# A change to a kernel

A Trainium2 kernel in raw Bass. Each change is traced through the code before it is run; then its result is given, and at the end why.

## The inputs

From the reference program:

~~~python
kernel_name = 'mk_prb_d4_jaxref_r8_6cdce6'
~~~

The reference program's inputs, by name, type and shape:

~~~text
L0_attn_x: float32 [2, 512, 256]
L0_attn_q_kernel: float32 [256, 256]
L0_attn_k_kernel: float32 [256, 64]
L0_attn_v_kernel: float32 [256, 64]
L0_attn_out_kernel: float32 [256, 256]
L0_ffn_router_w: float32 [256, 8]
L0_ffn_w1: float32 [8, 256, 512]
L0_ffn_v1: float32 [8, 256, 512]
L0_ffn_w2: float32 [8, 512, 256]
L1_attn_wq: float32 [256, 256]
L1_attn_bq: float32 [256]
L1_attn_wk: float32 [256, 256]
L1_attn_bk: float32 [256]
L1_attn_wv: float32 [256, 256]
L1_attn_bv: float32 [256]
L1_attn_wo: float32 [256, 256]
L1_attn_bo: float32 [256]
L1_ffn_SU_ug: float32 [256]
L1_ffn_SU_dp: float32 [1024]
L1_ffn_Wscale_ug: float32 [2048]
L1_ffn_Wscale_dp: float32 [256]
L1_ffn_W_up: float32 [1024, 256]
L1_ffn_W_gate: float32 [1024, 256]
L1_ffn_W_down: float32 [256, 1024]
L2_attn_Wq: float32 [256, 256]
L2_attn_bq: float32 [256]
L2_attn_Wk: float32 [256, 256]
L2_attn_bk: float32 [256]
L2_attn_Wv: float32 [256, 256]
L2_attn_bv: float32 [256]
L2_attn_Wo: float32 [256, 256]
L2_attn_bo: float32 [256]
L2_ffn_Wg: float32 [8, 256]
L2_ffn_W1: float32 [8, 128, 256]
L2_ffn_W2: float32 [8, 256, 128]
L2_ffn_W3: float32 [8, 128, 256]
L2_ffn_bias: float32 [8]
L3_attn_W_qkvz: float32 [256, 12288]
L3_attn_W_ba: float32 [256, 64]
L3_attn_conv_kernel: float32 [4, 1, 8192]
L3_attn_A_log: float32 [32]
L3_attn_dt_bias: float32 [32]
L3_attn_norm_weight: float32 [128]
L3_attn_W_out: float32 [4096, 256]
L3_ffn_lut: float32 [16]
L3_ffn_gate_idx: int32 [688, 256]
L3_ffn_up_idx: int32 [688, 256]
L3_ffn_down_idx: int32 [256, 688]
~~~

## The kernel

This version passes the check below. Parts that the changes do not touch are left out, as marked.

~~~python
from contextlib import ExitStack
import numpy as np
import concourse.bass as bass
from concourse import mybir
F32 = mybir.dt.float32
I32 = mybir.dt.int32
U32 = mybir.dt.uint32
ALU = mybir.AluOpType
ACT = mybir.ActivationFunctionType
AX = mybir.AxisListType
P = 128
B, T, C = 2, 512, 256
# ... lines 13 to 15 left out
NH, HD = 16, 16
HP = 32
HG = P // HP
NG = NH // HG
BANK = 512
class Stage:
    stale = []
    def __init__(self, nc, name):
        self.nc, self.name, self.ctx, self.sem_ctx, self.sems = nc, name, ExitStack(), ExitStack(), []
# ... lines 25 to 37 left out
    def buf(self, name, shape, dtype=F32):
        return self.ctx.enter_context(self.nc.sbuf_tensor(f"{self.name}_{name}", shape, dtype))
    def sem(self, name):
        self.sems.append(self.sem_ctx.enter_context(self.nc.semaphore(f"{self.name}_{name}")))
        return self.sems[-1]
def layer_norm(nc, name, ps, x, xn, mean_of, ident, ahead=None):
    with Stage(nc, name) as s:
# ... lines 45 to 52 left out
        with nc.Block() as block:
# ... lines 54 to 100 left out
            def _(act):
# ... lines 102 to 108 left out
                for b in range(B):
                    of = slice(b * ST, (b + 1) * ST)
                    act.wait_ge(var_ready, b + 1)
                    act.activation(rstd[:, of], ps[:, B + b, of], ACT.Sqrt,
                                   bias=eps[:, 0:1]).then_inc(std_ready, 1)
# ... lines 114 to 118 left out
    def __init__(self, s, d, weights, first, entries, buf=None):
        self.weights, self.first, self.d = weights, first, d
        buf = buf or s.buf
# ... lines 122 to 151 left out
        self.bias = s.buf("expert_bias", [P, E_ALL])
# ... lines 153 to 336 left out
def rope_and_experts(nc, whole, ps, d, x, xn, ident, looked_up):
    with Stage(nc, "a0") as s:
# ... lines 339 to 341 left out
        XS = 4
# ... lines 343 to 412 left out
        with nc.Block() as block:
# ... lines 414 to 457 left out
            def _(pe):
# ... lines 459 to 541 left out
                def gate(i, e):
                    pe.wait_ge(xt_ready, i + 1)
                    if i < E_ALL:
                        pe.wait_ge(w_loaded[i], 3 * 16)
                    if i >= 2:
                        pe.wait_ge(silu_ready, i - 1)
                    up(i, e, 0, H1, h_psum)
# ... lines 549 to 646 left out
            def _(act):
                def take_std(r):
# ... lines 649 to 651 left out
                    act.activation(rstd[:, r, :], ps[:, RMS_BANK[r], 0:ST], ACT.Sqrt, bias=eps[:, 0:1],
                                   scale=1.0 / C).then_inc(std_ready, 1)
                for t in range(NT):
                    kind, b, g = tile(t)
                    act.wait_ge(proj_ready, t + 1)
                    act.activation(qk[:, b * NG + g, kind, :], ps[:, t % 3, :], ACT.Copy).then_inc(raw_ready, 1)
# ... lines 658 to 667 left out
                for n in range(HG * GROUPS):
# ... lines 669 to 671 left out
                    act.activation(probs[:, n % PROBS, :], ps[:, score_bank[n], :], ACT.Exp,
                                   scale=HD ** -0.5).then_inc(probs_ready, 1)
                def take_x(i):
# ... lines 675 to 677 left out
                    act.activation(xt[:, i % 2, :, :].rearrange("p k t -> p (k t)"),
                                   ps[:, XT, 0:C], ACT.Copy).then_inc(xt_ready, 1)
# ... lines 680 to 684 left out
                def take_gated(i):
# ... lines 686 to 688 left out
                    act.activation(gt[:, i % 2, :, :].rearrange("p f t -> p (f t)"), ps[:, GT, :],
                                   ACT.Copy).then_inc(gt_ready, 1)
                def take_y(i):
# ... lines 692 to 694 left out
                    act.activation(y[:, i % 2, :], ps[:, Y + i % 2, 0:C], ACT.Copy,
                                   scale=xs[:, i % XS, C:C + 1]).then_inc(y_ready, 1)
# ... lines 697 to 707 left out
            def _(pool):
# ... lines 709 to 717 left out
                def turn_by_cos(t):
# ... lines 719 to 722 left out
                    pool.tensor_tensor(by_cos[:, t % 2, :], qk[:, b * NG + g, kind, :],
                                       turned[:, 0, t // NG, :], ALU.mult).then_inc(cos_done, 1)
# ... lines 725 to 745 left out
            def _(dve):
# ... lines 747 to 763 left out
                def turn_tables(r):
# ... lines 765 to 767 left out
                    for c in range(2):
                        dve.tensor_tensor(turned[:, c, r, :], rope[:, c, :], ps[:, RMS_BANK[r], :],
                                          ALU.mult).then_inc(turned_ready, 1)
                def turn_by_sin(t):
# ... lines 772 to 776 left out
                    dve.tensor_tensor(by_sin[:, t % 2, :], ps[:, SWAP_BANK + t % 2, :],
                                      turned[:, 1, t // NG, :], ALU.mult).then_inc(sin_done, 1)
# ... lines 779 to 794 left out
                def weigh_heads(i):
# ... lines 796 to 798 left out
                    dve.tensor_tensor(heads[:, i, :], mixed[:, i % 2, :], recip[:, i % 2, :],
                                      ALU.mult).then_inc(heads_ready, 1)
# ... lines 801 to 804 left out
                def gate(i):
                    dve.wait_ge(up_psum, i + 1)
                    dve.wait_ge(silu_ready, i + 1)
                    if i >= 2:
                        dve.wait_ge(gt_psum, i - 1)
                    dve.tensor_tensor(gated[:, i % 2, :], act_h[:, i % 2, :], ps[:, H3 + i % 2, :],
                                      ALU.mult).then_inc(gated_ready, 1)
# ... lines 812 to 832 left out
def alibi_attention(nc, ps, d, x, xn, norm, then):
    with Stage(nc, "a1") as s:
# ... lines 835 to 885 left out
        with nc.Block() as block:
# ... lines 887 to 1022 left out
            def _(act):
                def take_q(i):
                    act.wait_ge(q_psum, i + 1)
                    act.activation(q_all[:, i, :], ps[:, Q_BANK, :], ACT.Identity,
                                   bias=side[:, i % NG:i % NG + 1]).then_inc(q_ready, 1)
                def take_k(i):
                    act.wait_ge(k_psum, i + 1)
                    act.activation(k_all[:, i, :], ps[:, K_BANK, :], ACT.Identity,
                                   bias=bk[:, i % NG:i % NG + 1]).then_inc(k_taken, 1)
                def take_top(i):
# ... lines 1033 to 1035 left out
                    act.activation(top_rows[:, i % 2, :], ps[:, Q_BANK, :], ACT.Copy).then_inc(top_taken, 1)
                def take_v(t):
# ... lines 1038 to 1040 left out
                    act.activation(values[:, 2 * t:2 * t + 2, :, 0:HD],
                                   ps[:, K_BANK, :].rearrange("p (t h e) -> p t h e", t=2, h=NH),
                                   ACT.Copy).then_inc(v_taken, 1)
# ... lines 1044 to 1055 left out
                def copy_mixed(i):
# ... lines 1057 to 1059 left out
                    act.activation(mixed[:, i % 2, :], ps[:, Q_BANK + i % 2, :], ACT.Copy).then_inc(mixed_ready, 1)
                for n in range(ALL_UNITS):
# ... lines 1062 to 1065 left out
                    act.activation(probs[:, n % RING, :, 0:(ST - kt) * P], ps[:, banks(ALL_UNITS + n), 0:(ST - kt) * P],
                                   ACT.Exp, scale=HD ** -0.5).then_inc(probs_ready, 1)
# ... lines 1068 to 1071 left out
            def _(pool):
# ... lines 1073 to 1098 left out
                for i in range(NI):
                    pool.wait_ge(mixed_ready, i + 1)
                    pool.wait_ge(recip_ready, ST * (i + 1))
                    pool.tensor_tensor(heads[:, i, :], mixed[:, i % 2, :], recip[:, i % 2, :],
                                       ALU.mult).then_inc(heads_ready, 1)
# ... lines 1104 to 1148 left out
def linear_and_experts(nc, whole, ps, d, x, xn, ident, norm):
    with Stage(nc, "a2") as s:
        w = s.buf("w", [P, 3, KC, C])
        wo, bias, bo = s.buf("wo", [P, KC, C]), s.buf("bias", [P, 3, KC]), s.buf("bo", [P, KC])
# ... lines 1153 to 1156 left out
        def load(sp):
            route.load_first(sp)
            sp.dma_start(w[:, :, :, :], d["a2_w"].rearrange("q (k p) n -> p q k n", p=P)).then_inc(loaded, 16)
            sp.dma_start(bias[:, :, :], d["a2_bias"]).then_inc(loaded, 16)
# ... lines 1161 to 1194 left out
        with nc.Block() as block:
# ... lines 1196 to 1312 left out
            def _(act):
# ... lines 1314 to 1318 left out
                for t in range(NT):
# ... lines 1320 to 1322 left out
                    if kind == 2:
                        act.activation(val[:, m * B + b, :], at, ACT.Identity,
                                       bias=bias[:, kind, m:m + 1]).then_inc(val_ready, 1)
                        continue
                    act.activation(expo[:, n, :], at, ACT.Exp, bias=bias[:, kind, m:m + 1]).then_inc(exp_ready, 1)
                    act.activation(relu[:, n, :], at, ACT.Relu, bias=bias[:, kind, m:m + 1]).then_inc(relu_ready, 1)
                    n += 1
                def take_x(i):
# ... lines 1331 to 1333 left out
                    act.activation(xt[:, i % DEEP, :, :].rearrange("p k t -> p (k t)"), ps[:, XT[i % 2], 0:C],
                                   ACT.Copy).then_inc(xt_ready, 1)
# ... lines 1336 to 1340 left out
                def take_y(i):
# ... lines 1342 to 1344 left out
                    act.activation(y[:, i % YS, :], ps[:, Y[i % 2], 0:C], ACT.Copy,
                                   scale=xs[:, i, C:C + 1]).then_inc(y_ready, 1)
# ... lines 1347 to 1365 left out
            def _(dve):
# ... lines 1367 to 1378 left out
                for n in range(KC * B):
                    dve.wait_ge(phi_ready, n + 1)
                    dve.wait_ge(val_ready, n + 1)
                    dve.tensor_tensor(val[:, n, :], expo[:, n, :], val[:, n, :], ALU.mult).then_inc(kv_ready, 1)
                for n in range(KC * B):
                    dve.wait_ge(kv_ready, n + 1)
                    dve.tensor_tensor_scan(total[:, n, :], ones[:, :], val[:, n, :], 0.0,
                                           ALU.mult, ALU.add).then_inc(total_ready, 1)
                for n in range(KC * B):
                    phi(KC * B + n)
                for b in range(B):
                    for m in range(KC):
# ... lines 1391 to 1393 left out
                        dve.scalar_tensor_tensor(total[:, n, :], expo[:, KC * B + n, :], HD ** -0.5,
                                                 total[:, n, :], ALU.mult, ALU.mult).then_inc(ctx_ready, 1)
# ... lines 1396 to 1401 left out
                def gate(i):
                    dve.wait_ge(silu_ready, i + 1)
                    if i >= DEEP:
                        dve.wait_ge(gt_psum, i - DEEP + 1)
                    dve.tensor_tensor(gated[:, i % DEEP, :], act_h[:, i % 2, :], ps[:, H[i % 2], FF:2 * FF],
                                      ALU.mult).then_inc(gated_ready, 1)
# ... lines 1408 to 1434 left out
        self.gate, self.up = s.buf("w_gate", [P, KC, self.INTER]), s.buf("w_up", [P, KC, self.INTER])
# ... lines 1436 to 1460 left out
def hadamard_layer(nc, s, ps, d, x, xn, looked_up, weights):
# ... lines 1462 to 1478 left out
    with nc.Block() as block:
# ... lines 1480 to 1520 left out
        def _(act):
            for q in range(4):
                act.wait_ge(w_psum, q + 1)
                act.activation(w_down[:, 2 * q:2 * q + 2, :].rearrange("p f n -> p (f n)"), ps[:, 4 + q, :],
                               ACT.Copy, scale=1.0 / 32).then_inc(w_ready, 1)
            for n in range(KC * B):
                act.wait_ge(xh_psum, n + 1)
                act.activation(xh[:, n // B, n % B * T:(n % B + 1) * T], ps[:, n, :], ACT.Copy,
                               scale=1.0 / 16).then_inc(xh_ready, 1)
            act.wait_ge(small, 6 * 16)
            for t in range(TILES):
                act.wait_ge(up_ready, t + 1)
                act.activation(act_h[:, t % 2, :], ps[:, t % 2, :], ACT.Silu,
                               scale=sc_gate[:, t // B:t // B + 1]).then_inc(silu_ready, 1)
        @block.vector
        def _(dve):
            dve.wait_ge(small, 6 * 16)
            dve.tensor_tensor(sc_both[:, :], sc_up[:, :], su_dp[:, :], ALU.mult).then_inc(both_ready, 1)
            for k in range(KC):
                dve.tensor_scalar(signed[:, k, :], xn[:, k, :], su_ug[:, k:k + 1], None,
                                  ALU.mult).then_inc(signed_ready, 1)
# ... lines 1542 to 1546 left out
            for t in range(TILES):
# ... lines 1548 to 1551 left out
                dve.scalar_tensor_tensor(gated[:, t % 4, :], ps[:, 2 + t % 2, :], sc_both[:, f:f + 1],
                                         act_h[:, t % 2, :], ALU.mult, ALU.mult).then_inc(gated_ready, 1)
                for n in (2 * t, 2 * t + 1):
                    look.unit(dve, n, n, LUT // 2 + n // 4)
            for b in range(B):
                dve.wait_ge(down_done, TILES - B + b + 1)
                for m in range(KC):
                    part = x[:, m, b * T:(b + 1) * T]
                    dve.scalar_tensor_tensor(part, ps[:, 4 + b * KC + m, :], sc_dp[:, m:m + 1], part,
                                             ALU.mult, ALU.add).then_inc(added, 1)
KH, VPK = 16, 2
VH = KH * VPK
TAPS = 4
CH = T // P
PR = B * VPK
def delta_and_looked_up(nc, ps, d, x, xn, norm, looked_up):
    K_G, K_NBETA, K_BETA, K_NEG, K_LEFT, K_END, K_GC = range(7)
# ... lines 1569 to 1571 left out
    F_TILES = WF * B
    W = CH * KH
    SB = 16
# ... lines 1575 to 1580 stand in the diff
    g_dram = nc.dram_tensor("a3_g_dram", (TT * VH, P), F32).ap()
    with Stage(nc, "a3") as s:
        w_ba, dt_bias, a_log = s.buf("w_ba", [P, KC, 2 * VH]), s.buf("dt_bias", [P, VH]), s.buf("a_log", [P, VH])
# ... lines 1584 to 1592 left out
        w_qkv, w_z = s.buf("w_qkv", [P, KC, 4 * P]), s.buf("w_z", [P, KC, VPK * P])
        w_out = s.buf("w_out", [P, VPK, C])
# ... lines 1595 to 1620 left out
        zs = s.buf("zs", [P, 2, TT, VPK * P])
        low, decay, grown = (s.buf(n, [P, PR, P]) for n in ("low", "decay", "grown"))
        gc_turned, gc_rows = s.buf("gc_turned", [P, 2, P]), s.buf("gc_rows", [P, 2, PR, P])
        v0, v0_off = s.buf("v0", [P, 3, PR, P]), s.buf("v0_off", [P, 3, PR, HP])
# ... lines 1625 to 1631 stand in the diff
        xf, sq, xnorm, out_t = (s.buf(n, [P, PR, P]) for n in ("xf", "sq", "xnorm", "out_t"))
        sums, var, rstd = s.buf("sums", [P, PR]), s.buf("var", [P, PR]), s.buf("rstd", [P, PR])
        act_h = [of[:, :, :].rearrange("p r t -> p (r t)") for of in (sq, out_t)]
# ... lines 1635 to 1638 left out
        def sems(*names):
            return [s.sem(n) for n in names]
        (filled,) = sems("filled")
        (filled_raw, cleared) = sems("filled_raw", "cleared")
        (ba_ready, g_act, g_step, sums_ready, gates_ready) = sems(
            "ba_ready", "g_act", "g_step", "sums_ready", "gates_ready")
        (proj_ready, raw_ready, conv_step, conv_ready, qkv_ready, z_ready, zs_ready) = sems(
            "proj_ready", "raw_ready", "conv_step", "conv_ready", "qkv_ready", "z_ready", "zs_ready")
        (kq_ready, vrow_psum, krow_psum, low_ready, decay_ready, grown_ready) = sems(
            "kq_ready", "vrow_psum", "krow_psum", "low_ready", "decay_ready", "grown_ready")
        (gc_psum, gc_turned_ready, gc_stored) = sems("gc_psum", "gc_turned_ready", "gc_stored")
        gc_loaded = sems("gc_loaded0", "gc_loaded1")
        (at_ready, v0_ready, qg_ready, vrow_ready, krow_ready) = sems(
            "at_ready", "v0_ready", "qg_ready", "vrow_ready", "krow_ready")
        (v0_stored, off_loaded, l_loaded, sub_step, sub_done, t_stored, t_loaded, widened) = sems(
            "v0_stored", "off_loaded", "l_loaded", "sub_step", "sub_done", "t_stored", "t_loaded", "widened")
        (wa_psum, wa_ready, a_psum, za_ready, tb_ready, wb_psum, wb_ready, b_psum) = sems(
            "wa_psum", "wa_ready", "a_psum", "za_ready", "tb_ready", "wb_psum", "wb_ready", "b_psum")
        (zh_ready, th_ready, wc_psum, wc_ready, c_psum, inv_ready) = sems(
            "zh_ready", "th_ready", "wc_psum", "wc_ready", "c_psum", "inv_ready")
        (ks_psum, rest_ready, x_psum, vnew_ready, o_psum, ds_psum, state_ready) = sems(
            "ks_psum", "rest_ready", "x_psum", "vnew_ready", "o_psum", "ds_psum", "state_ready")
# ... lines 1661 to 1666 stand in the diff
        SMALL = 13
        BG, BK, BT, BO, BW, BZ, BH, BR = range(8)
        PROJ = (BW, BZ, BH)
# ... lines 1670 to 1676 left out
        def bank(n):
            return ps[:, n, :].rearrange("p (r t) -> p r t", r=PR)
        def narrow(n):
            return ps[:, n, 0:PR * HP].rearrange("p (r t) -> p r t", r=PR)
        def upper(n):
            return ps[:, n, PR * P // 2:].rearrange("p (r t) -> p r t", r=PR)
        def lower(n):
            return ps[:, n, 0:PR * P // 2].rearrange("p (r t) -> p r t", r=PR)
        def gate(kind, w, r):
            tt, vh = r // VPK * CH + w % CH, w // CH * VPK + r % VPK
            return gates[:, kind * TT + tt, vh:vh + 1]
# ... lines 1688 to 1706 left out
        with nc.Block() as block:
            @block.sync
            def _(sp):
                def load_gates(w):
# ... lines 1711 to 1714 left out
                    rows = g_dram.rearrange("(b c n) t -> c b n t", b=B, c=CH)[c, :, VPK * h:VPK * (h + 1), :]
                    sp.dma_start(gc_rows[:, w % 2, :, :].rearrange("p (b v) t -> p b v t", b=B),
                                 rows.partition_broadcast(P)).then_inc(gc_loaded[w % 2], 16)
                def spread(w):
                    sp.wait_ge(v0_ready, PR * (w + 1))
                    sp.dma_start(v_dram[w % 2, 0:P * PR * P].rearrange("(p r c) -> p r c", p=P, r=PR),
                                 v0[:, w % 3, :, :]).then_inc(v0_stored, 16)
                    if w >= 1:
                        sp.wait_ge(off_loaded, 64 * w)
                    for k in range(4):
                        of = slice(k * HP, k * HP + SB)
                        sp.dma_start(v0_off[of, w % 3, :, SB:],
                                     v0[of, w % 3, :, k * HP + SB:(k + 1) * HP]).then_inc(off_loaded, 16)
# ... lines 1728 to 1782 left out
            def _(pe):
# ... lines 1784 to 1801 left out
                def part(w, n):
# ... lines 1803 to 1805 left out
                    if n % 2 == 0:
                        at = bg_parts.index(parts[n])
                        if at:
# ... lines 1809 to 1814 stand in the diff
                    g, t = parts[n]
                    if t < 8:
                        project(g, t, (BG, BK)[n % 2])
                    else:
                        project_z(g, t - 8, (BG, BK)[n % 2])
                def make_scores(w):
                    before = parts_of(w - 3)
                    if before:
# ... lines 1823 to 1828 stand in the diff
                    for b in range(B):
                        mm = pe.matmul(bank(BK)[:, 2 * b:2 * b + 2, :], chunk(w, 1, b),
                                       qkv[:, w // CH % 2, 0:2, b, w % CH * P:(w % CH + 1) * P],
                                       start=True, stop=True)
                    mm.then_inc(kq_ready, 1)
                def turn_values(w):
# ... lines 1835 to 1838 left out
                    for r in range(PR):
                        mm = pe.transpose(bank(BT)[:, r, :], chunk(w, 2 + r % VPK, r // VPK), ident[:, :])
# ... lines 1841 to 1846 left out
                def join_a(w):
# ... lines 1848 to 1851 left out
                    for r in range(PR):
                        for q in Q4:
                            mm = pe.matmul(narrow(BW)[q, r, :], v0_off[q, w % 3, r, :], t_wide[q, 1, r, :],
                                           start=True, stop=True)
                    mm.then_inc(wa_psum, 1)
                def close_a(w):
                    pe.wait_ge(wa_ready, w + 1)
# ... lines 1859 to 1864 stand in the diff
                    for r in range(PR):
                        for k in range(3):
                            q, at_col = Q4[k], Q4[k % 2]
                            mm = pe.matmul(lower(BH)[q, r, at_col], t_wide[q, 0, r, :], wa[q, r, :],
                                           start=True, stop=True)
                    mm.then_inc(a_psum, 1)
                def join_b(w):
                    pe.wait_ge(tb_ready, w + 1)
                    for r in range(PR):
                        for k in (0, 2):
                            mm = pe.matmul(narrow(BW)[Q4[k + 1], r, :], v0[Q4[k], w % 3, r, Q4[k + 1]],
                                           tb[Q4[k], r, :], start=True, stop=True)
                    mm.then_inc(wb_psum, 1)
                def close_b(w):
                    pe.wait_ge(wb_ready, w + 1)
                    pe.wait_ge(za_ready, w + 1)
                    for r in range(PR):
                        for k in (0, 2):
                            pe.matmul(bank(BZ)[Q4[k], r, Q4[k + 1]], wb[Q4[k + 1], r, :], za[Q4[k + 1], r, :],
                                      start=True, stop=True)
                        mm = pe.matmul(lower(BH)[Q4[1], r, Q4[0]], za[Q4[1], r, :], wb[Q4[1], r, :],
                                       start=True, stop=True)
# ... lines 1887 to 1901 stand in the diff
                    if w >= 2:
                        pe.wait_ge(ot_ready, w - 1)
# ... lines 1904 to 1906 left out
                    for b in range(B):
                        mm = pe.matmul(bank(BR)[:, VPK * b:VPK * (b + 1), :], chunk(w, 1, b),
                                       state[:, VPK * b:VPK * (b + 1), :], start=True, stop=True)
                    mm.then_inc(ks_psum, 1)
                def solve(w):
                    if w % CH == 0:
# ... lines 1913 to 1918 stand in the diff
                        mm = pe.matmul(bank(BR)[:, r, :], inv[:, w % 2, r, :], right, start=True, stop=True)
                    mm.then_inc(x_psum, 1)
# ... lines 1921 to 1953 left out
                def project_out(w):
# ... lines 1955 to 1961 left out
                    for m in range(KC):
                        for v in range(VPK):
                            mm = pe.matmul(bank(BO)[:, B * m:B * (m + 1), :], w_out[:, v, m * P:(m + 1) * P],
                                           out_t[:, v::VPK, :], start=v == 0, stop=v == VPK - 1)
# ... lines 1966 to 2096 left out
            def _(act):
                def copy_raw(g, t, of):
# ... lines 2099 to 2102 left out
                    act.activation(raw[:, mt, b, TAPS - 1:], ps[:, of, :], ACT.Copy).then_inc(raw_ready, 1)
# ... lines 2104 to 2111 left out
                def part(w, n):
                    parts = parts_of(w)
                    if n < len(parts):
                        g, t = parts[n]
                        if t < 8:
# ... lines 2117 to 2122 stand in the diff
                def grow(w):
                    act.wait_ge(gc_loaded[w % 2], 16 * (w // 2 + 1))
                    if w >= 1:
                        act.wait_ge(qg_ready, w)
                    act.activation(grown[:, :, :], gc_rows[:, w % 2, :, :], ACT.Exp).then_inc(grown_ready, 1)
                def make_values(w):
                    act.wait_ge(vrow_psum, w + 1)
                    act.activation(v_row[:, w % 4, :, :], bank(BT), ACT.Copy).then_inc(vrow_ready, 1)
                def make_keys(w):
                    act.wait_ge(krow_psum, w + 1)
                    for r in range(PR):
                        act.activation(k_row[:, w % 4, r, :], bank(BT)[:, r // VPK, :], ACT.Copy,
                                       scale=gate(K_LEFT, w, r)).then_inc(krow_ready, 1)
                def copy_tb(w):
                    act.wait_ge(a_psum, w + 1)
                    act.activation(tb[0:3 * HP, :, :], lower(BH)[0:3 * HP, :, 0:HP], ACT.Copy).then_inc(tb_ready, 1)
                def copy_wb(w):
                    act.wait_ge(wb_psum, w + 1)
# ... lines 2141 to 2153 stand in the diff
                        act.activation(v_new[:, r, :], bank(BR)[:, r, :], ACT.Copy,
                                       scale=gate(K_BETA, w, r)).then_inc(vnew_ready, 1)
                def square(w):
# ... lines 2157 to 2162 left out
                def copy_out(w):
# ... lines 2164 to 2166 left out
                    act.activation(out_t[:, :, :], bank(BR), ACT.Copy, scale=nw[:, 0:1]).then_inc(ot_ready, 1)
# ... lines 2168 to 2173 left out
                act.activation(a_log[:, :], a_log[:, :], ACT.Exp).then_inc(g_act, 1)
# ... lines 2175 to 2177 left out
                act.activation(z_b[:, :, :], z_b[:, :, :], ACT.Exp, scale=-1.0).then_inc(g_act, 1)
                act.wait_ge(g_act, 3)
                act.activation(z_b[:, :, :], z_b[:, :, :], ACT.Ln, bias=1.0).then_inc(g_act, 1)
# ... lines 2181 to 2183 left out
                for kind, n in ((K_LEFT, 5), (K_NEG, 6), (K_END, 7)):
                    act.activation(gates[:, kind * TT:(kind + 1) * TT, :],
                                   gates[:, kind * TT:(kind + 1) * TT, :], ACT.Exp).then_inc(g_act, 1)
# ... lines 2187 to 2189 left out
                silu(0, 0)
                for t in range(5, 8):
                    copy_raw(0, t, PROJ[t % 3])
# ... lines 2193 to 2198 stand in the diff
                silu(0, 2)
                f_silu(2)
                silu(0, 3)
                make_values(0)
                for n in range(3):
# ... lines 2204 to 2209 stand in the diff
                make_values(1)
                for n in range(3):
                    part(-1, n)
# ... lines 2213 to 2215 left out
                    silu_z(0, n, PROJ[n % 3])
                for t in range(WF, F_TILES):
                    f_silu(t)
# ... lines 2219 to 2224 stand in the diff
                        new_values(w - 1)
                    part(w, 0)
                    if made(w):
# ... lines 2228 to 2239 left out
                    if made(w - 1):
                        square(w - 1)
                    if silus:
# ... lines 2243 to 2255 stand in the diff
            @block.gpsimd
            def _(pool):
# ... lines 2258 to 2265 left out
                def normed(w):
# ... lines 2267 to 2269 left out
                    pool.tensor_tensor(xnorm[:, :, :], xf[:, :, :],
                                       rstd[:, :].unsqueeze(2).broadcast_to([P, PR, P]), ALU.mult
                                       ).then_inc(xnorm_ready, 1)
                def substitute(w):
# ... lines 2274 to 2282 left out
                    for j in range(1, SB - 1):
                        n = SB - 1 - j
                        pool.wait_ge(sub_step, steps * w + 2 * j)
                        pool.tensor_tensor(term[:, 0:j, j + 1:], z[:, 0:j, j:j + 1].broadcast_to([HP, j, n]),
                                           rows[:, j:j + 1, j + 1:].broadcast_to([HP, j, n]),
                                           ALU.mult).then_inc(sub_step, 1)
# ... lines 2289 to 2301 left out
            def _(dve):
                def convolve(g, i, j):
# ... lines 2304 to 2306 left out
                    if j == 0:
# ... lines 2308 to 2310 left out
                        dve.tensor_scalar(to, rows, tap, None, ALU.mult).then_inc(conv_step, 1)
                        return
                    dve.wait_ge(conv_step, 12 * g + 3 * i + j)
                    dve.scalar_tensor_tensor(to, rows, tap, to, ALU.mult,
# ... lines 2315 to 2320 left out
                def make_low(w):
                    dve.wait_ge(gc_loaded[w % 2], 16 * (w // 2 + 1))
                    if w >= 1:
                        dve.wait_ge(decay_ready, w)
                    for r in range(PR):
                        dve.scalar_tensor_tensor(low[:, r, :], gc_rows[:, w % 2, r, :], gate(K_GC, w, r), floor[:, :],
                                                 ALU.subtract, ALU.min).then_inc(low_ready, 1)
                def make_at(w):
                    dve.wait_ge(kq_ready, w + 1)
                    dve.wait_ge(decay_ready, w + 1)
                    dve.tensor_tensor(
                        at[:, w % 4, :, :].rearrange("p (b v) t -> p b v t", b=B),
                        bank(BK)[:, 0::2, :].unsqueeze(2).broadcast_to([P, B, VPK, P]),
                        decay[:, :, :].rearrange("p (b v) t -> p b v t", b=B), ALU.mult).then_inc(at_ready, 1)
                def make_v0(w):
                    dve.wait_ge(kq_ready, w + 1)
                    dve.wait_ge(decay_ready, w + 1)
# ... lines 2338 to 2343 stand in the diff
                        qg[:, w % 4, :, :].rearrange("p (b v) t -> p b v t", b=B),
                        qkv[:, w // CH % 2, 0, :, w % CH * P:(w % CH + 1) * P].unsqueeze(2).broadcast_to(
                            [P, B, VPK, P]),
                        grown[:, :, :].rearrange("p (b v) t -> p b v t", b=B), ALU.mult).then_inc(qg_ready, 1)
                def widen(w):
                    dve.wait_ge(t_loaded, 16 * (w + 1))
                    dve.tensor_tensor(t_wide[:, :, :, :].rearrange("p k r (h c) -> p (k r) h c", h=2),
                                      t_narrow[:, :, :, :].rearrange("p k r c -> p (k r) c").unsqueeze(2).broadcast_to(
                                          [P, 2 * PR, 2, SB]),
                                      side[:, :, :].unsqueeze(1).broadcast_to([P, 2 * PR, 2, SB]),
                                      ALU.mult).then_inc(widened, 1)
                def close_wa(w):
                    dve.wait_ge(wa_psum, w + 1)
                    dve.tensor_tensor(wa[:, :, :], narrow(BW), ident32[:, :].unsqueeze(1).broadcast_to([P, PR, HP]),
                                      ALU.add).then_inc(wa_ready, 1)
                def copy_za(w):
                    dve.wait_ge(a_psum, w + 1)
                    for k in (1, 3):
                        cp = dve.tensor_copy(za[Q4[k], :, :], bank(BZ)[Q4[k], :, Q4[k]])
# ... lines 2363 to 2369 stand in the diff
                    dve.wait_ge(ks_psum, grown_before(w))
                    dve.wait_ge(vrow_ready, w + 1)
                    for r in range(PR):
                        dve.scalar_tensor_tensor(rest[:, r, :], bank(BR)[:, r, :], gate(K_NEG, w, r),
                                                 v_row[:, w % 4, r, :], ALU.mult, ALU.add).then_inc(rest_ready, 1)
                def gated(w):
# ... lines 2376 to 2381 left out
                    dve.scalar_tensor_tensor(xf[:, :, :].rearrange("p (b v) t -> p b (v t)", b=B),
                                             bank(BO).rearrange("p (b v) t -> p b (v t)", b=B), float(P) ** -0.5,
                                             zs[:, w // CH % 2, w % CH::CH, :], ALU.mult, ALU.mult).then_inc(xf_ready, 1)
                def carry(w):
# ... lines 2386 to 2391 left out
                    for r in range(PR):
                        dve.scalar_tensor_tensor(state[:, r, :], state[:, r, :], gate(K_END, w, r),
                                                 bank(BR)[:, r, :], ALU.mult, ALU.add).then_inc(state_ready, 1)
                def reduce(w):
# ... lines 2396 to 2398 left out
                    dve.tensor_scalar(var[:, :], sums[:, :], 1.0 / P, 1e-6, ALU.mult, ALU.add).then_inc(var_ready, 1)
# ... lines 2400 to 2405 left out
                def f_mul(t):
# ... lines 2407 to 2411 left out
                    dve.tensor_tensor(f_gated[t % 4][0:rows, :], act_h[t % 2][0:rows, :],
                                      ps[0:rows, f_bank(t, 1), :], ALU.mult).then_inc(gated_ready, 1)
# ... lines 2414 to 2417 left out
                        dve.tensor_tensor(to, to, ps[:, F_OUT[m], :], ALU.add).then_inc(f_added, 1)
                def kind(k):
# ... lines 2420 to 2426 stand in the diff
                dve.tensor_tensor(z_a[:, :, :], ba[:, :, VH:], dt_bias[:, :].unsqueeze(1).broadcast_to([P, TT, VH]),
                                  ALU.add).then_inc(g_step, 1)
                dve.wait_ge(g_act, 1)
                dve.tensor_scalar(a_log[:, :], a_log[:, :], -1.0, None, ALU.mult).then_inc(g_step, 1)
# ... lines 2431 to 2434 left out
                dve.tensor_tensor(kind(K_G), z_b[:, :, :], a_log[:, :].unsqueeze(1).broadcast_to([P, TT, VH]),
                                  ALU.mult).then_inc(g_step, 1)
# ... lines 2437 to 2441 left out
                dve.tensor_copy(kind(K_GC), gc).then_inc(g_step, 1)
# ... lines 2443 to 2445 left out
                dve.tensor_tensor(kind(K_LEFT), total, kind(K_GC), ALU.subtract).then_inc(g_step, 1)
# ... lines 2447 to 2454 left out
                dve.tensor_scalar(kind(K_NBETA), kind(K_BETA), -1.0, None, ALU.mult).then_inc(g_step, 1)
                dve.wait_ge(g_step, 7)
                dve.tensor_scalar(kind(K_NEG), kind(K_NEG), -1.0, None, ALU.mult).then_inc(gates_ready, 1)
                dve.wait_ge(gates_ready, 1)
                f_mul(0)
                make_low(0)
# ... lines 2461 to 2466 stand in the diff
                    convolve(0, 3, j)
                f_mul(2)
                make_qg(0)
                make_low(1)
                conv(-2, 0)
                f_mul(3)
# ... lines 2473 to 2478 stand in the diff
                conv(-1, 0)
                f_mul(5)
# ... lines 2481 to 2486 left out
                for n in (BZ, BH):
                    dve.memset(ps[:, n, :], 0.0).then_inc(cleared, 1)
                f_add(1)
                for w in range(W + 2):
# ... lines 2491 to 2495 left out
                    if made(w + 2):
                        make_v0(w + 2)
# ... lines 2498 to 2503 stand in the diff
                    if made(w + 2):
                        make_qg(w + 2)
# ... lines 2506 to 2537 left out
def _constants():
# ... lines 2539 to 2541 left out
    inv = (f(1.0) / (f(10000.0) ** frac)).astype(f)
    ang = np.arange(T, dtype=f)[:, None] * inv[None, :]
# ... lines 2544 to 2638 left out
        ps = s.ctx.enter_context(nc.psum_tensor("ps", [P, 8, BANK], F32))
# ... lines 2640 to 2673 left out
~~~

## The check

Each version is built for the chip and then run in the instruction-level simulator with its race detector on. The run must end, and the outputs must be finite and agree with the reference within bounds. A version can fail by a data race, a semaphore race, a deadlock, NaN or inf, wrong values, a read of memory that it has not written, or a refusal by the build. The simulator fills memory that was never written with NaN and refuses most reads of bytes that still belong to an earlier tile.

## Change 1, to the kernel above

~~~diff
--- before.py
+++ after.py
@@ -1575,6 +1575,7 @@
     NB = P // SB
     Q4 = [slice(k * HP, (k + 1) * HP) for k in range(4)]
     FIRST, SECOND = slice(0, P // 2), slice(P // 2, P)
+    NEAR, FAR = VPK, PR - VPK
     PITCH = SB * PR * P + SB
     v_dram = nc.dram_tensor("a3_v_dram", (2, NB * PITCH), F32).ap()
     t_dram = nc.dram_tensor("a3_t_dram", (2, P, 2, PR, SB), F32).ap()
@@ -1625,7 +1626,9 @@
         l16, z16, term = s.buf("l16", [HP, 2, SB * SB]), s.buf("z16", [HP, 2, 2, SB * SB]), s.buf("term", [HP, SB, SB])
         t_narrow, t_wide = s.buf("t_narrow", [P, 2, PR, SB]), s.buf("t_wide", [P, 2, PR, HP])
         wa, wb, za, tb = (s.buf(n, [P, PR, HP]) for n in ("wa", "wb", "za", "tb"))
-        wc, z_half, t_half = (s.buf(n, [P, PR, P // 2]) for n in ("wc", "z_half", "t_half"))
+        t_half = s.buf("t_half", [P, PR, P // 2])
+        wc = s.buf("wc", [P, NEAR, P // 2])
+        decay_far, v_far = s.buf("decay_far", [P, FAR, P // 2]), s.buf("v_far", [P, 3, FAR, P // 2])
         inv = s.buf("inv", [P, 2, PR, P])
         at, qg, v_row, k_row = (s.buf(n, [P, 4, PR, P]) for n in ("at", "qg", "v_row", "k_row"))
         state, rest, v_new = (s.buf(n, [P, PR, P]) for n in ("state", "rest", "v_new"))
@@ -1661,6 +1664,7 @@
         (xf_ready, sq_ready, var_ready, rstd_ready, xnorm_ready, ot_psum, ot_ready, y_psum, added) = sems(
             "xf_ready", "sq_ready", "var_ready", "rstd_ready", "xnorm_ready", "ot_psum",
             "ot_ready", "y_psum", "added")
+        (decay_far_ready, far_ready, t_far_ready) = sems("decay_far_ready", "far_ready", "t_far_ready")
         (stored,) = sems("stored")
         (up_ready, silu_ready, gated_ready, down_done, f_added) = sems(
             "f_up_ready", "f_silu_ready", "f_gated_ready", "f_down_done", "f_added")
@@ -1809,6 +1813,7 @@
                             wait_part(pe, bg_parts[at - 1])
                     elif n == 1:
                         pe.wait_ge(v0_ready, PR * (w + 3))
+                        pe.wait_ge(far_ready, w + 3)
                         pe.wait_ge(at_ready, w + 3)
                     else:
                         wait_part(pe, parts[n - 2])
@@ -1823,6 +1828,7 @@
                         wait_part(pe, before[len(before) // 2 * 2 - 1])
                     elif w >= 1:
                         pe.wait_ge(v0_ready, PR * w)
+                        pe.wait_ge(far_ready, w)
                         pe.wait_ge(at_ready, w)
                     if w % CH == 0:
                         pe.wait_ge(qkv_ready, 4 * (w // CH) + 4 if w else 2)
@@ -1859,6 +1865,7 @@
                     if w >= 1:
                         pe.wait_ge(inv_ready, w)
                         pe.wait_ge(th_ready, w)
+                        pe.wait_ge(t_far_ready, FAR * w)
                     for r in range(PR):
                         for q in Q4:
                             pe.matmul(bank(BZ)[q, r, q], wa[q, r, :], t_wide[q, 0, r, :], start=True, stop=True)
@@ -1887,15 +1894,21 @@
                     mm.then_inc(b_psum, 1)
                 def join_c(w):
                     pe.wait_ge(th_ready, w + 1)
-                    for r in range(PR):
-                        mm = pe.matmul(upper(BW)[SECOND, r, :], v0[FIRST, w % 3, r, SECOND], t_half[FIRST, r, :],
-                                       start=True, stop=True)
+                    pe.wait_ge(zh_ready, w + 1)
+                    pe.wait_ge(far_ready, w + 1)
+                    for r in range(NEAR):
+                        pe.matmul(upper(BW)[SECOND, r, :], v0[FIRST, w % 3, r, SECOND], t_half[FIRST, r, :],
+                                  start=True, stop=True)
+                        mm = pe.matmul(upper(BW)[FIRST, r, :], v_far[SECOND, w % 3, r, :],
+                                       inv[SECOND, w % 2, NEAR + r, SECOND], start=True, stop=True)
                     mm.then_inc(wc_psum, 1)
                 def close_c(w):
                     pe.wait_ge(wc_ready, w + 1)
-                    pe.wait_ge(zh_ready, w + 1)
-                    for r in range(PR):
-                        mm = pe.matmul(bank(BZ)[FIRST, r, SECOND], wc[SECOND, r, :], z_half[SECOND, r, :],
+                    pe.wait_ge(t_far_ready, FAR * (w + 1))
+                    for r in range(NEAR):
+                        pe.matmul(bank(BZ)[FIRST, r, SECOND], wc[SECOND, r, :],
+                                  inv[SECOND, w % 2, r, SECOND], start=True, stop=True)
+                        mm = pe.matmul(upper(BH)[FIRST, r, :], t_half[FIRST, NEAR + r, :], wc[FIRST, r, :],
                                        start=True, stop=True)
                     mm.then_inc(c_psum, 1)
                 def recall(w):
@@ -1913,6 +1926,7 @@
                         pe.wait_ge(vrow_ready, w + 1)
                     else:
                         pe.wait_ge(rest_ready, PR * grown_before(w))
+                    pe.wait_ge(zh_ready, w + 1)
                     pe.wait_ge(inv_ready, w + 1)
                     for r in range(PR):
                         right = v_row[:, w % 4, r, :] if w % CH == 0 else rest[:, r, :]
@@ -2117,6 +2131,13 @@
                             copy_raw(g, t, (BG, BK)[n % 2])
                         else:
                             silu_z(g, t - 8, (BG, BK)[n % 2])
+                def make_decay_far(w):
+                    act.wait_ge(gc_loaded[w % 2], 16 * (w // 2 + 1))
+                    if w >= 1:
+                        act.wait_ge(far_ready, w)
+                    for r in range(FAR):
+                        act.activation(decay_far[SECOND, r, :], gc_rows[SECOND, w % 2, NEAR + r, FIRST], ACT.Exp,
+                                       bias=gate(K_GC, w, NEAR + r)[SECOND, :], scale=-1.0).then_inc(decay_far_ready, 1)
                 def make_decay(w):
                     act.wait_ge(low_ready, PR * (w + 1))
                     act.activation(decay[:, :, :], low[:, :, :], ACT.Exp).then_inc(decay_ready, 1)
@@ -2141,13 +2162,22 @@
                     act.activation(wb[:, :, :], narrow(BW), ACT.Copy).then_inc(wb_ready, 1)
                 def copy_half(w):
                     act.wait_ge(b_psum, w + 1)
-                    act.activation(t_half[FIRST, :, :], lower(BH)[FIRST, :, :], ACT.Copy).then_inc(th_ready, 1)
+                    act.activation(t_half[FIRST, 0:NEAR, :], lower(BH)[FIRST, 0:NEAR, :],
+                                   ACT.Copy).then_inc(th_ready, 1)
+                def copy_top(w):
+                    act.activation(inv[FIRST, w % 2, :, FIRST], bank(BZ)[FIRST, :, FIRST], ACT.Copy)
+                def copy_far(w):
+                    for r in range(NEAR, PR):
+                        act.activation(t_half[FIRST, r, :], lower(BH)[FIRST, r, :], ACT.Copy,
+                                       scale=gate(K_NBETA, w, r)[FIRST, :]).then_inc(t_far_ready, 1)
                 def copy_wc(w):
                     act.wait_ge(wc_psum, w + 1)
-                    act.activation(wc[SECOND, :, :], upper(BW)[SECOND, :, :], ACT.Copy).then_inc(wc_ready, 1)
-                def copy_whole(w):
+                    act.activation(wc[:, :, :], upper(BW)[:, 0:NEAR, :], ACT.Copy).then_inc(wc_ready, 1)
+                def copy_corners(w):
                     act.wait_ge(c_psum, w + 1)
-                    act.activation(inv[:, w % 2, :, :], bank(BZ), ACT.Copy).then_inc(inv_ready, 1)
+                    act.activation(inv[FIRST, w % 2, 0:NEAR, SECOND], bank(BZ)[FIRST, 0:NEAR, SECOND], ACT.Copy)
+                    act.activation(inv[FIRST, w % 2, NEAR:, SECOND], upper(BH)[FIRST, 0:FAR, :],
+                                   ACT.Copy).then_inc(inv_ready, 1)
                 def new_values(w):
                     act.wait_ge(x_psum, w + 1)
                     for r in range(PR):
@@ -2193,6 +2223,7 @@
                 silu(0, 1)
                 f_silu(0)
                 act.wait_ge(gates_ready, 1)
+                make_decay_far(0)
                 make_decay(0)
                 grow(0)
                 f_silu(1)
@@ -2204,6 +2235,7 @@
                     part(-2, n)
                 make_keys(0)
                 f_silu(3)
+                make_decay_far(1)
                 make_decay(1)
                 grow(1)
                 f_silu(4)
@@ -2219,6 +2251,7 @@
                 for w in range(W + 2):
                     silus = parts_of(w) if w % CH == 1 else []
                     if made(w + 2):
+                        make_decay_far(w + 2)
                         make_decay(w + 2)
                         grow(w + 2)
                     if made(w - 1):
@@ -2243,13 +2276,15 @@
                         silu(w // CH + 1, 1)
                     if made(w):
                         copy_wc(w)
+                        copy_top(w)
+                        copy_far(w)
                     if silus:
                         silu(w // CH + 1, 2)
                     part(w, 2)
                     if silus:
                         silu(w // CH + 1, 3)
                     if made(w):
-                        copy_whole(w)
+                        copy_corners(w)
                     part(w, 3)
                     if made(w + 2):
                         make_keys(w + 2)
@@ -2338,6 +2373,12 @@
                     for r in range(PR):
                         dve.scalar_tensor_tensor(v0[:, w % 3, r, :], bank(BK)[:, 2 * (r // VPK) + 1, :], gate(K_NBETA, w, r),
                                                  decay[:, r, :], ALU.mult, ALU.mult).then_inc(v0_ready, 1)
+                def make_far(w):
+                    dve.wait_ge(kq_ready, w + 1)
+                    dve.wait_ge(decay_far_ready, FAR * (w + 1))
+                    dve.tensor_tensor(v_far[SECOND, w % 3, :, :],
+                                      bank(BK)[SECOND, 3, FIRST].unsqueeze(1).broadcast_to([P // 2, FAR, P // 2]),
+                                      decay_far[SECOND, :, :], ALU.mult).then_inc(far_ready, 1)
                 def make_qg(w):
                     dve.wait_ge(grown_ready, w + 1)
                     dve.tensor_tensor(
@@ -2363,7 +2404,7 @@
                     cp.then_inc(za_ready, 1)
                 def copy_z_half(w):
                     dve.wait_ge(b_psum, w + 1)
-                    dve.tensor_copy(z_half[SECOND, :, :], bank(BZ)[SECOND, :, SECOND]).then_inc(zh_ready, 1)
+                    dve.tensor_copy(inv[SECOND, w % 2, :, SECOND], bank(BZ)[SECOND, :, SECOND]).then_inc(zh_ready, 1)
                 def make_right(w):
                     if w % CH == 0:
                         return
@@ -2420,7 +2461,8 @@
                     return gates[:, k * TT:(k + 1) * TT, :]
                 dve.memset(raw[:, :, :, 0:TAPS - 1], 0.0).then_inc(filled_raw, 1)
                 dve.memset(v0_off[:, :, :, :], 0.0).then_inc(filled_raw, 1)
-                dve.wait_ge(filled_raw, 2)
+                dve.memset(inv[:, :, :, :], 0.0).then_inc(filled_raw, 1)
+                dve.wait_ge(filled_raw, 3)
                 dve.wait_ge(small, SMALL * 16)
                 dve.wait_ge(ba_ready, 1)
                 ba = ps[:, 0, :].rearrange("p (t n) -> p t n", t=TT)
@@ -2461,6 +2503,7 @@
                 for j in range(TAPS):
                     convolve(0, 2, j)
                 make_v0(0)
+                make_far(0)
                 f_mul(1)
                 make_at(0)
                 for j in range(TAPS):
@@ -2473,6 +2516,7 @@
                 for j in range(1, TAPS):
                     conv(-2, j)
                 make_v0(1)
+                make_far(1)
                 f_mul(4)
                 make_at(1)
                 make_qg(1)
@@ -2498,6 +2542,7 @@
                     if made(w):
                         widen(w)
                     if made(w + 2):
+                        make_far(w + 2)
                         make_at(w + 2)
                     if made(w):
                         close_wa(w)
~~~

### Trace

1. The hunks in order.
- NEAR=2, FAR=2.
- Buffers: `wc` shrinks to [P,2,64], `z_half` goes, `decay_far` [P,2,64] and `v_far` [P,3,2,64] arrive.
- Three semaphores.
- PE waits on `far_ready` in `part` and `make_scores`; `t_far_ready` in `close_a`.
- `join_c`/`close_c` rewritten: banks BW, BZ, and the upper half of BH.
- `solve` waits on `zh_ready`.
- ACT: `make_decay_far`, narrower `copy_half`, `copy_top`, `copy_far`, `copy_wc` on all partitions, `copy_corners` instead of `copy_whole`, with their calls.
- DVE: `make_far`, `copy_z_half` into `inv`, a memset of `inv`, calls of `make_far`.

2. Space. Per partition, `z_half` and two rows of `wc` give back 1024 + 512 bytes; 512 + 1536 are added. Net growth is 512 bytes; the stage total cannot be formed from the printed lines.

3. Algebra, near rows 0 and 1. `wc[SECOND]` = v0[FIRST,SECOND]^T · T, then BZ[FIRST,SECOND] = wc^T · Z, with Z now read from `inv[SECOND, w % 2, r, SECOND]`. This is the former product.

4. Algebra, far rows 2 and 3. `v_far[i,j]` = (k_i·k_j)·exp(gc_i − gc_j), with i in SECOND and j in FIRST. The score is BK index 3; `make_v0` uses `2 * (r // VPK) + 1`, which is 3 for r=2,3, and that k·k block is symmetric. `make_low` gives row minus gate, so decay[j,i] = exp(gc_i − gc_j); `scale=-1.0` with the gate as bias gives the same number at (i,j). The factor −beta_j is missing from `v_far`, but `copy_far` scales partition j of `t_half` by `K_NBETA`. `close_c` then forms sum_j T[j,m]·(−beta_j)·(V·Z)[j,n], which equals the old result. Does the lost `floor` min matter? K_G is the product of the softplus value and the negated exponential, so gc falls and the exponent is at most about 0 for i > j. No overflow arises.

5. Are all bytes of `inv` that `solve` reads written? The FIRST/FIRST block comes from `copy_top`; FIRST/SECOND from `copy_corners` (BZ for 0:2, upper BH for 2:4); SECOND/SECOND from `copy_z_half`; SECOND/FIRST only from the memset. Formerly that last block was copied from BZ, where nothing wrote it after the clearing memset, so zero is right. It stays right if nothing else writes `inv`. The definitions of `f_gated` at 1635-1638 are left out, so an alias there cannot be examined; the printed alias names only `sq` and `out_t`.

6. Does the memset precede the other writers? DVE waits `filled_raw` 3 before its later increments, and the first `copy_top` hangs on `b_psum`, which depends on DVE products such as `v0_ready` and `wa_ready`. Ordered.

7. Reuse of the `inv` slot. At w=2, slot 0 was read by `solve(0)`. `new_values(w - 1)` in iteration w places `solve(0)` with iteration 1, before `close_b(2)`. MATMULs complete in program order, so `b_psum` 3 covers those reads. DVE waits on it directly in `copy_z_half`, ACT in `copy_half` ahead of `copy_top`. The reads of `inv` in `join_c(0)` and `close_c(0)` are older still.

8. `copy_top` has neither wait nor increment. Its source was finished by the `b_psum` that `copy_half(w)` waited for earlier on ACT. Can PE overwrite BZ FIRST meanwhile? `close_c` waits `t_far_ready` 2(w+1), incremented by `copy_far` behind `copy_top`. The Trainium skill describes the ScalarE queue as strict FIFO, so that count also places the earlier copy. `solve` takes `inv_ready` from the last copy in `copy_corners`, behind both uncounted copies on that same queue. The same order closes it.

9. Bank collisions. DVE reads BZ partitions 64-127 in `copy_z_half`, while ACT reads BZ 0-63 in `copy_top`. The Trainium skill says that collisions are by bank and 32-partition quadrant, so these do not meet. `close_c` writes BZ FIRST and BH FIRST only after `t_far_ready`, so no ACT read of BH or BZ is open. `copy_corners` reads both; `close_a(w+1)` waits `inv_ready` w+1, `th_ready` w+1 and `t_far_ready` 2(w+1). DVE's BZ read is covered by `join_c`'s `zh_ready`.

10. Row tiles. `join_c` alternates K=FIRST into BW SECOND with K=SECOND into BW FIRST. These are distinct row tiles in one bank, but on disjoint quadrants; the measured error is for the same bank and quadrant, while the vendor's wording bars different row tiles from one bank at the same time. `close_c` alternates BZ (K=SECOND) and BH (K=FIRST), which are different banks. Every matmul has `start=True, stop=True` and nothing accumulates, so cleared bits do not hurt.

11. `upper(BH)` is columns 256-511, `lower(BH)` 0-255; four rows of 64 each, so indices 0 and 1 fit. `copy_wc` reads both halves of BW for rows 0 and 1, all written by `join_c`.

12. `decay_far` and `far_ready`. w=0: ACT gives `decay_far_ready` 2, DVE waits 2 and gives `far_ready` 1. w=1: ACT waits 1, gives 4; DVE gives 2. In iteration w, ACT waits `far_ready` w+2, from `make_far(w+1)` in DVE iteration w−1. `grow(w + 2)` already waits `qg_ready` w+2 from a later point in that DVE iteration, so no new cycle follows. `part(w,1)` waits w+3: -2→1, -1→2, 0→3, matching `make_far(w + 2)`, and BK is not rewritten while read.

13. `gc_rows` reuse: the waits of `load_gates` are left out. `make_decay_far(w)` sits before `grow(w)` on ACT, which also reads the slot, so a wait on `grown_ready` would cover the new read. Bias column K_GC is ready after `act.wait_ge(gates_ready, 1)`.

14. `v_far` slot w%3 is overwritten by `make_far(w+3)`, which follows `make_v0(w+3)` on DVE. The old `join_c(w)` already read the v0 slot with the same index, so the same ordering serves it.

15. Could `join_c`'s earlier `zh_ready` wait deadlock? `copy_z_half` needs `b_psum` from `close_b`, which precedes `join_c`. Its place among DVE calls and PE's order between `join_c` and `close_c` are left out; no printed line makes a cycle.

16. Operands: `make_far` has one PSUM input and one SBUF input, both starting at partition 64, with fp32 output. The ACT bias and scale are [64,1] slices starting with their data. All legal.

17. No printed line yields a failure. The riskiest access is the unsignalled `copy_top`, closed by `pe.wait_ge(t_far_ready, FAR * (w + 1))` and the later `inv_ready`. Remaining doubt lies in an unseen alias of `inv` and the unseen place of `copy_z_half`. The forecast is a pass.

Verdict before the run: it passes the check (chance of passing: 77 in 100).

### Result

The version passed the check. It also gave the right result on a Trainium2 chip.

## Why change 1 passed

A near version failed with a data race:

~~~text
PsumBankConflict: PSUM bank conflict (core 0): PE WRITE(ps) and the earlier Activation READ(ps) both use PSUM bank 5, partitions 0-31, and nothing orders them: the earlier instruction is Activation instruction #577 and engine PE is only synchronized with Activation instructions through #576.
Prior Instruction I-20265 : ACT Activation out=[dt.float32@a3_inv_set:[[1024, 64], [128, 4], [1, 64]]] in=[dt.float32@ps_set+2560:[[4096, 64], [128, 4], [1, 64]], 0, 1, 0] func=ActivationFunctionType.Copy 
[cut]
~~~

From that version to this one:

~~~diff
--- before.py
+++ after.py
@@ -2277,6 +2277,6 @@
                     if made(w):
                         copy_wc(w)
+                        copy_top(w)
                         copy_far(w)
-                        copy_top(w)
                     if silus:
                         silu(w // CH + 1, 2)
~~~

The easiest place to break was `copy_top(w)`, which reads `bank(BZ)[FIRST, :, FIRST]` and carries no increment of its own. `close_c(w)` then writes `bank(BZ)[FIRST, r, SECOND]`: other columns, but the same bank and quadrants.

What keeps it right is `pe.wait_ge(t_far_ready, FAR * (w + 1))`, together with the call order `copy_top(w)` before `copy_far(w)`. The last `t_far_ready` increment comes from an instruction behind `copy_top` on ACT. The Trainium skill calls ScalarE's queue strict FIFO, and the checker likewise credits PE with Activation instructions "through #576".

The near version had the two calls the other way round. Its count of 2 per chunk was reached by `copy_far`, and `copy_top` came after. The message fits: offset 2560 is 5 × 512, so bank 5 is BZ; the prior ACT copy writes a 64-column block of `a3_inv`; it is #577, one past the last ordered instruction. The PE write is likely the BZ matmul in `close_c`, since the message does not name it.

The deciding rule, that two engines must be ordered on one bank and 32-partition quadrant even at disjoint columns, is a skill page's; the message agrees on bank and quadrant, though it does not print the columns of the PE write. The near version on a chip: not run.

The trace in hindsight. The forecast was right. Step 8 decided it: it asked whether PE could overwrite BZ while the uncounted `copy_top` was still reading, and closed that with `t_far_ready` being incremented behind it. Step 9 drew the bank consequence. 

Step 5 left a possible alias of `inv` open, step 13 the waits of `load_gates`, and step 15 the place of `copy_z_half` and PE's call order, all on left-out lines. Step 14 leaned on the ordering of the older `v0` reads. The pass shows no fault from these in the run made, and the chip gave the right result as well.

To carry over. When a PSUM read without its own increment relies on a later instruction's count on the same ACT queue, check that the counted instruction really follows it, and treat a write to other columns of the same bank and quadrant as a conflict.
